# A change to a kernel

A Trainium2 kernel in raw Bass. Each change is traced through the code before it is run; then its result is given, and at the end why.

## The inputs

From the reference program:

~~~python
kernel_name = 'mk_recurrent_d2_jaxref_r8_7c6531'
~~~

The reference program's inputs, by name, type and shape:

~~~text
L0_attn_qkv: float32 [1, 2048, 128]
L0_attn_Wq: float32 [128, 128]
L0_attn_bq: float32 [128]
L0_attn_Wk: float32 [128, 32]
L0_attn_bk: float32 [32]
L0_attn_Wv: float32 [128, 32]
L0_attn_bv: float32 [32]
L0_attn_Wo: float32 [128, 128]
L0_attn_bo: float32 [128]
L0_attn_slopes: float32 [16]
L0_ffn_norm_weight: float32 [128]
L0_ffn_router_weight: float32 [16, 128]
L0_ffn_router_bias: float32 [16]
L0_ffn_fc1_weight: float32 [16, 512, 128]
L0_ffn_fc1_bias: float32 [16, 512]
L0_ffn_fc2_weight: float32 [16, 128, 512]
L0_ffn_fc2_bias: float32 [16, 128]
L1_attn_W_rvk: float32 [384, 128]
L1_attn_W_out: float32 [128, 128]
L1_attn_time_decay: float32 [128]
L1_attn_time_first: float32 [128]
L1_ffn_gate_w: float32 [128, 8]
L1_ffn_gate_b: float32 [8]
L1_ffn_w1: float32 [8, 128, 512]
L1_ffn_b1: float32 [8, 512]
L1_ffn_w2: float32 [8, 512, 128]
L1_ffn_b2: float32 [8, 128]
L1_ffn_ws1: float32 [128, 512]
L1_ffn_bs1: float32 [512]
L1_ffn_ws2: float32 [512, 128]
L1_ffn_bs2: float32 [128]
~~~

## The kernel

This version passes the check below. Parts that the changes do not touch are left out, as marked.

~~~python
import concourse.bass as bass
import numpy as np
from concourse import mybir
from contextlib import ExitStack
F32, BF16, U32 = mybir.dt.float32, mybir.dt.bfloat16, mybir.dt.uint32
ALU, ACT, AX = mybir.AluOpType, mybir.ActivationFunctionType, mybir.AxisListType
T, D, P = 2048, 128, 128
TT = T // P
QC = 512
NCH = T // QC
TPC = QC // P
EPS = 1e-5
H, KVH, DH = 16, 4, 8
G = H // KVH
SCALE = float(DH) ** -0.5
BLK = 32
BIAS_ROWS = 8
KROWS = 3 * BLK
HIDDEN = -1e30
E0, F0 = 16, 512
CAP = T // E0
FT = F0 // P
TAB = D + E0
ACCW = D + 1
E1, F1 = 8, 512
LOWEST = -3.0e38
BATCH = 4
TOPK_FROM, TOPK_EVERY, EXPERT_STEPS = 24, 4, 1
NEG_BIG = -1e38
def schedule():
    chunks = [(g, c) for g in range(KVH) for c in (range(NCH) if g % 2 == 0 else reversed(range(NCH)))]
    max_units, first_max = [], [0]
    quads = []
    for k, (g, c) in enumerate(chunks):
        max_units += [(k, j, a, kc) for j in range(G) for a in range(TPC) for kc in range(c + 1)]
        first_max.append(len(max_units))
        quads += [(k, kt) for kt in range(TPC * (c + 1))]
    n_chunks, n_max = len(chunks), len(max_units)
    order, side, done, turned = [], [], 0, 0
    late = []
    topk = [("topk", i) for i in range(3 * CAP // 8)]
    experts = [("gather", e) for e in range(BATCH)]
    for b in range(E0 // BATCH):
        es = range(BATCH * b, BATCH * (b + 1))
        for e in es:
            experts += [("fc1", e), ("take", e), ("hidden", e)]
        experts.append(("gelu", b))
        for e in es:
            experts += [("fc2", e), ("y", e), ("scatter", e)]
            if e + BATCH < E0:
                experts.append(("gather", e + BATCH))
    experts += [("wT", 0), ("f0", 0), ("silu0", 0)]
    early = [("v", c) for c in range(NCH)] + [("route", 0), ("probs", 0)] + [("routeT", i) for i in range(NCH)]
    free = {"gather", "scatter"}
    def emit_max(n):
        nonlocal done, turned
        for _ in range(min(n, n_max - done)):
            order.append(("max", done))
            done += 1
            if topk and done > TOPK_FROM and (done - TOPK_FROM) % TOPK_EVERY == 0:
                order.append(topk.pop(0))
                if not topk:
                    order.append(("token_of", 0))
            if done % 2 == 0 and early:
                order.append(early.pop(0))
            if turned < n_chunks and done == min(first_max[turned + 1] + 5, n_max):
                order.append(("turn_max", turned))
                turned += 1
    emit_max(first_max[1] + 12)
    n_exp = 0
    for m, (k, kt) in enumerate(quads):
# ... lines 72 to 78 left out
            n_exp += 1
            share = (kt * G + j + 1) / (size * G)
            emit_max(int(start_done + (need - start_done) * share) - done)
        if m:
            order.append(("pv", m - 1))
        for at, step in list(late):
            if at <= m:
                order.append(step)
                late.remove((at, step))
        if not topk and experts:
            for _ in range(EXPERT_STEPS):
                while experts and experts[0][0] in free:
                    order.append(experts.pop(0))
                if experts:
                    order.append(experts.pop(0))
# ... lines 94 to 100 left out
MAX_BANKS = (0, 1, 7)
SIDE = ("v", "route", "turn_max", "turn_out", "routeT", "token_of", "fc1", "take", "hidden", "fc2", "y", "wT", "attnT", "s0", "xn1")
def two_layers(nc, x_d, Wq_d, bq_d, Wk_d, bk_d, Wv_d, bv_d, Wo_d, bo_d, slopes_d, nw_d, rw_d, rb_d, fc1_d, fc1b_d,
               fc2_d, fc2b_d, Wrvk_d, Wout_d, decay_d, first_d, gw_d, gb_d, w1_d, b1_d, w2_d, b2_d, ws1_d, bs1_d,
               ws2_d, bs2_d, out_d):
    chunks, max_units, quads, order = schedule()
    side_at = {step: i + 1 for i, step in enumerate(s for s in order if s[0] in SIDE)}
    last_max = {max_units[n][0]: n for n in range(len(max_units))}
    last_quad = {k: m for m, (k, kt) in enumerate(quads)}
    NK = len(chunks)
    with ExitStack() as ctx:
        def sb(name, shape, dt=F32):
            return ctx.enter_context(nc.sbuf_tensor(name, shape, dt))
        def sem(name):
            return ctx.enter_context(nc.semaphore(name))
        def scratch(name, shape, dt=F32):
            return nc.dram_tensor(name, shape, dt, kind="Internal").ap()
        bank = [ctx.enter_context(nc.psum_tensor(f"bank{i}", [P, QC], F32)) for i in range(8)]
        q_parts_d = scratch("q_parts_d", (NCH, 3, D, QC), BF16)
        k_parts_d = scratch("k_parts_d", (NCH, 3, KVH * DH, QC), BF16)
        bias_d = scratch("bias_d", (NCH, 6, 3, H, QC), BF16)
        rows_d = scratch("rows_d", (4, T), BF16)
        table_d = scratch("table_d", (T, TAB))
        sums_d = scratch("sums_d", (T, ACCW))
        q_stack = sb("q_stack", [P, NCH, H, QC], BF16)
        k_stack = sb("k_stack", [P, KVH, T], BF16)
        x = sb("x", [P, TT, D])
        xn = sb("xn", [P, TT, D])
        xnT = sb("xnT", [P, T])
        v_aug = sb("v_aug", [P, TT, KVH, BLK])
        arena = sb("arena", [P, 16384])
        routeT = sb("routeT", [P, TT * ACCW])
# ... lines 133 to 147 left out
        rb_rows = sb("rb_rows", [P, E0])
# ... lines 149 to 151 left out
        ident = sb("ident", [P, P])
# ... lines 153 to 159 left out
        var_eps = sb("var_eps", [P, TT])
        rstd = sb("rstd", [P, TT])
        minus_half = sb("minus_half", [P, TT])
        mean_sq = sb("mean_sq", [P, TT])
        rrms = sb("rrms", [P, TT])
        logits = sb("logits", [P, TT, E0])
        probs = sb("probs", [P, TT, E0])
        row_max = sb("row_max", [P, TT])
        row_sum = sb("row_sum", [P, TT])
        top8 = sb("top8", [E0, 8])
        top_at = sb("top_at", [E0, CAP], U32)
        top_at_f = sb("top_at_f", [E0, CAP])
        token_of = sb("token_of", [CAP, E0], U32)
        part_max = sb("part_max", [P, 3, G, TPC, NCH])
        neg_max = sb("neg_max", [P, 2, G * TPC])
        max_part = sb("max_part", [G * TPC, 2, 3, P], BF16)
        max_rest = sb("max_rest", [G * TPC, 2, P])
        out_rec = sb("out_rec", [P, TPC, G])
        gates1 = sb("gates1", [P, TT, E1])
# ... lines 179 to 190 left out
        def part(lo, *shape):
            n = int(np.prod(shape))
            v = arena[:, lo:lo + n]
            return v if len(shape) == 1 else v.rearrange("p (a b) -> p a b", a=shape[0])
        q_f, q_rest = part(0, 2, QC), part(1024, 2, QC)
        q_part = part(2048, 1536).bitcast(BF16).rearrange("p (i a t) -> p i a t", i=2, a=3)
        KD = KVH * DH
# ... lines 198 to 203 left out
        NP = 8
# ... lines 205 to 221 left out
        PP = lay1[:, 9216:9216 + T + 1]
        AA = lay1[:, 11272:11272 + T + 1]
        BB = lay1[:, 13328:13328 + T + 1]
        r_T, k_T = lay1k[:, 0:T], lay1k[:, T:2 * T]
        NHS = 8
# ... lines 227 to 237 left out
        slope_b = sb("slope_b", [H, 3], BF16)
        slope_f = sb("slope_f", [H, 3])
        i_hi, hi_f = routeT[0:H, 0:TT], routeT[0:H, TT:4 * TT].rearrange("p (a b) -> p a b", a=3)
        i_lo, lo_f = routeT[0:H, 128:256], routeT[0:H, 1280:1664].rearrange("p (a b) -> p a b", a=3)
        hi_b = routeT[0:H, 384:432].bitcast(BF16).rearrange("p (n a b) -> p n a b", n=2, a=3)
        lo_b = routeT[0:H, 512:896].bitcast(BF16).rearrange("p (n a b) -> p n a b", n=2, a=3)
        const_rows = routeT[0:TT, 1024:1280].bitcast(BF16).rearrange("p (n b) -> p n b", n=4)
        x_in = [sem(f"x_in{i}") for i in range(NCH)]
        wqk_in = sem("wqk_in")
        weights_in = sem("weights_in")
        ident_ready = sem("ident_ready")
        positions_ready = sem("positions_ready")
        consts_ready = sem("consts_ready")
# ... lines 251 to 270 left out
        logits_ready = sem("logits_ready")
# ... lines 272 to 285 left out
        neg_max_ready = sem("neg_max_ready")
        max_rows_in = [sem(f"max_rows_in{i}") for i in range(2)]
        exp_ps = sem("exp_ps")
        probsT_ready = sem("probsT_ready")
        pv_done = sem("pv_done")
        out_sb_ready = sem("out_sb_ready")
        top_ready = sem("top_ready")
        side_ps = sem("side_ps")
        side_read = sem("side_read")
        fc1_in = [sem(f"fc1_in{i}") for i in range(2)]
        fc2_in = [sem(f"fc2_in{i}") for i in range(2)]
        fc2b_in = sem("fc2b_in")
        taken_in = [sem(f"taken_in{i}") for i in range(BATCH)]
        gelu0_ready = sem("gelu0_ready")
        scattered = sem("scattered")
# ... lines 301 to 334 left out
        N_WEIGHTS = 17
        @block.sync
        def _(sp):
            x_v = x_d[0].rearrange("(a p) d -> p a d", p=P)
            def load_x(i):
                sp.dma_start(x[:, TPC * i:TPC * (i + 1), :], x_v[:, TPC * i:TPC * (i + 1), :]).then_inc(x_in[i], 16)
# ... lines 341 to 353 left out
            NB = E0 * FT
# ... lines 355 to 399 left out
            def load_fc1(e):
                sp.dma_start(fc1_raw[:, e % 2, :].rearrange("p (a d) -> p a d", a=FT),
                             fc1_d[e].rearrange("(a p) d -> p a d", p=P)).then_inc(fc1_in[e % 2], 16)
            def load_fc2(e):
                sp.dma_start(fc2_raw[:, e % 2, :], fc2_d[e]).then_inc(fc2_in[e % 2], 16)
# ... lines 405 to 407 left out
            for kind, n in order:
                if kind == "turn_max":
                    g, c = chunks[n]
                    sp.wait_ge(side_read, side_at[kind, n])
                    for i, r in enumerate((6, 7, BLK + 6)):
                        sp.dma_start(q_stack[r:r + 1, c, G * g:G * (g + 1), :].rearrange("o h (a b) -> o (h a) b", b=P),
                                     max_part[:, n % 2, i, :]).then_inc(max_rows_in[n % 2], 16)
                elif kind == "fc1" and n + 2 < E0:
                    sp.wait_ge(side_ps, side_at[kind, n])
                    load_fc1(n + 2)
                elif kind == "fc2" and n + 2 < E0:
                    sp.wait_ge(side_ps, side_at[kind, n])
                    load_fc2(n + 2)
                elif kind == "y" and n == E0 - 1:
                    sp.dma_start(wrvk_raw, Wrvk_d.rearrange("(a p) c -> p a c", p=P)).then_inc(wT_in, 16)
                    sp.dma_start(wout_raw, Wout_d).then_inc(wT_in, 16)
# ... lines 424 to 440 left out
        def _(pool):
            steps = [0]
            def link(ins):
                steps[0] += 1
                ins.then_inc(pool_step, 1)
                pool.wait_ge(pool_step, steps[0])
            def inverse_root(out, in_, ts=slice(0, TT)):
                link(pool.tensor_scalar(var_eps[:, ts], in_, EPS, None, ALU.add))
                return pool.tensor_tensor(out, var_eps[:, ts], minus_half[:, ts], ALU.pow)
            def positions(out, step, mult):
                return pool.iota(out, pattern=[[step, out.shape[1]]], base=0, channel_multiplier=mult,
                                 allow_small_or_imprecise_dtypes=True)
            link(pool.memset(ident[:, :], 0.0))
            pool.affine_select(out=ident[:, :], in_=ident[:, :], compare_op=ALU.not_equal, fill=1.0, base=0,
                               pattern=[[-1, P]], channel_multiplier=1).then_inc(ident_ready, 1)
            positions(i_hi, P, 0)
            positions(i_lo, 1, 0).then_inc(positions_ready, 1)
            pool.memset(minus_half[:, :], -0.5)
            for n in range(NCH):
# ... lines 460 to 468 left out
                elif n == 1:
# ... lines 470 to 473 left out
                    pool.affine_select(out=hide_k[:, :], in_=hide_k[:, :], compare_op=ALU.is_ge, fill=HIDDEN, base=0,
                                       pattern=[[1, P]], channel_multiplier=-1)
                    pool.tensor_copy(ident_b[:, :], ident[:, :]).then_inc(consts_ready, 1)
                elif n == 2:
                    pool.wait_ge(const_rows_out, 16)
                    for a in range(3):
# ... lines 480 to 482 left out
                        pool.dma_start(k_stack[r + 2:r + 8, :, :],
                                       rows_d[2:3, :].unsqueeze(1).broadcast_to([6, KVH, T])).then_inc(const_in, 16)
                        pool.dma_start(q_stack[r + 6:r + 8, :, :, :].rearrange("r c h t -> r (c h) t"),
                                       rows_d[3:4, 0:QC].unsqueeze(1).broadcast_to([2, NCH * H, QC])
# ... lines 487 to 490 left out
            link(pool.tensor_tensor(mean_sq[:, :], mv[:, :, 1], rstd[:, :], ALU.mult))
            link(pool.tensor_tensor(mean_sq[:, :], mean_sq[:, :], rstd[:, :], ALU.mult))
            inverse_root(rrms[:, :], mean_sq[:, :]).then_inc(rrms_ready, 1)
            pool.memset(ones_row[:, :], 1.0)
            pool.memset(combine[:, :, :], 1.0)
            positions(iota8[:, :], 1, 0)
            link(pool.memset(zeros[:, :], 0.0))
            pool.dma_start(sums_d.rearrange("(a p) w -> p a w", p=P),
                           zeros[:, :].unsqueeze(1).broadcast_to([P, TT, ACCW])).then_inc(sums_zero, 16)
            pool.wait_ge(weights_in, 16 * N_WEIGHTS)
            pool.wait_ge(xn_ready, TT)
            pool.wait_ge(rrms_ready, 1)
            link(pool.tensor_tensor(x_route, xn[:, :, :], nw_rows[:, :].unsqueeze(1).broadcast_to([P, TT, D]),
# ... lines 504 to 508 left out
            pool.dma_start(table_v[:, :, 0:D], x_route).then_inc(table_out, 16)
            pool.wait_ge(probs_ready, 1)
            pool.dma_start(table_v[:, :, D:TAB], probs[:, :, :]).then_inc(table_out, 16)
            pool.wait_ge(table_out, 32)
            pool.wait_ge(sums_zero, 16)
            for kind, n in order:
                if kind == "gather":
                    pool.wait_ge(side_read, side_at["token_of", 0] if n < BATCH else side_at["y", n - BATCH])
                    pool.indirect_dma_start(
                        taken[:, n % BATCH, :], None, table_d,
                        bass.IndirectOffsetOnAxis(ap=token_of[:, n:n + 1], axis=0)).then_inc(taken_in[n % BATCH], 16)
                elif kind == "scatter":
                    pool.wait_ge(side_read, side_at["y", n])
                    if n:
                        pool.wait_ge(scattered, 16 * n)
                    pool.indirect_dma_start(
                        sums_d, bass.IndirectOffsetOnAxis(ap=token_of[:, n:n + 1], axis=0), weighted[:, n % 2, :], None,
                        compute_op=ALU.add).then_inc(scattered, 16)
                elif kind == "s0":
                    ts = slice(TPC * n, TPC * (n + 1))
# ... lines 529 to 531 left out
        def _(act):
            steps = [0]
            def link(ins):
                steps[0] += 1
                ins.then_inc(act_step, 1)
                act.wait_ge(act_step, steps[0])
            def bias_hi(c):
                if c >= 2:
                    act.wait_ge(bias_out[c - 2], 32)
                for n in range(2):
                    last = act.activation(
                        hi_w[:, c % 2, n].rearrange("h a (i t) -> h a i t", i=TPC),
                        hi_b[:, n, :, TPC * c:TPC * (c + 1)].unsqueeze(3).broadcast_to([H, 3, TPC, P]), ACT.Copy)
                last.then_inc(hi_ready, 1)
            for c in range(NCH):
                act.wait_ge(turned_ps, c + 1)
# ... lines 548 to 552 left out
                for out in (q_f[:, c % 2, :], q_part[:, c % 2, 0, :]):
                    last = act.activation(out, bank[2 + c % 2][:, :], ACT.Identity, bias=bqs[:, :], scale=SCALE)
                last.then_inc(q_f_ready, 1)
                act.wait_ge(k_ps, c + 1)
                for out in (k_f[:, c % 2, :], k_part[:, c % 2, 0, :]):
                    last = act.activation(out, bank[4 + c % 2][0:KD, :], ACT.Identity, bias=bk[:, :])
                last.then_inc(k_f_ready, 1)
                if c == 0:
                    act.wait_ge(bias_tables, 1)
                    for n in range(2):
                        act.activation(shared[:, n], slope_b[:, :].unsqueeze(2).broadcast_to([H, 3, QC]), ACT.Copy)
                    for n in range(2):
                        last = act.activation(shared[:, 2 + n].rearrange("h a (i t) -> h a i t", i=TPC),
                                              lo_b[:, n].unsqueeze(2).broadcast_to([H, 3, TPC, P]), ACT.Copy)
                    last.then_inc(shared_ready, 1)
                bias_hi(c)
            act.wait_ge(bias_turned, 2)
# ... lines 570 to 573 left out
            act.wait_ge(const_rows_out, 16)
            def evacuate(kind, n, out, in_):
                act.wait_ge(side_ps, side_at[kind, n])
                act.activation(out, in_, ACT.Copy).then_inc(side_read, 1)
            for kind, n in order:
                if kind == "exp":
# ... lines 580 to 586 left out
                elif kind == "pv" and n == last_quad[quads[n][0]]:
                    k = quads[n][0]
                    act.wait_ge(pv_done, n + 1)
                    if k >= 2:
                        act.wait_ge(side_ps, side_at["turn_out", k - 2])
                    act.activation(out_sb[:, k % 2, :], bank[5][:, :], ACT.Copy).then_inc(out_sb_ready, 1)
                elif kind == "route":
                    act.wait_ge(shifted_ready, 1)
                    act.activation(probs[:, :, :], probs[:, :, :], ACT.Exp).then_inc(exp0_ready, 1)
                elif kind == "routeT":
                    evacuate(kind, n, routeT[0:E0, QC * n:QC * (n + 1)], bank[6][0:E0, :])
                elif kind == "fc1":
                    evacuate(kind, n, fc1T, bank[6][:, :])
                elif kind == "fc2":
                    evacuate(kind, n, fc2T, bank[6][:, :])
                elif kind == "take":
                    evacuate(kind, n, takenT, bank[6][:, 0:CAP])
                elif kind == "gelu":
                    act.wait_ge(side_read, side_at["hidden", BATCH * (n + 1) - 1])
                    act.activation(hidden0, hidden0, ACT.Gelu).then_inc(gelu0_ready, 1)
                elif kind == "silu0":
# ... lines 608 to 649 left out
        def _(dve):
            steps = [0]
            def link(ins):
                steps[0] += 1
                ins.then_inc(dve_step, 1)
                dve.wait_ge(dve_step, steps[0])
            def settle(s, n):
                dve.wait_ge(s, n)
            def stats(tiles):
                for t in tiles:
                    last = dve.bn_stats(bn[:, t, :], x[:, t, :])
                link(last)
                for t in tiles:
                    last = dve.bn_aggr(mv[:, t, :], bn[:, t, :])
                last.then_inc(stats_ready, 1)
            def normalise(tiles):
                for t in tiles:
                    dve.tensor_scalar(xn[:, t, :], x[:, t, :], mv[:, t, 0:1], rstd[:, t:t + 1], ALU.subtract, ALU.mult
                                      ).then_inc(xn_ready, 1)
# ... lines 669 to 677 left out
            for i_f, f, b in ((i_hi, hi_f, hi_b), (i_lo, lo_f, lo_b)):
# ... lines 679 to 682 left out
                last = dve.scalar_tensor_tensor(b[:, 1], f, -1.0, b[:, 0], ALU.mult, ALU.subtract)
            last.then_inc(bias_tables, 1)
            dve.wait_ge(wqk_in, 64)
            dve.tensor_copy(Wqp[:, :].rearrange("i (d h) -> i d h", h=H), Wq[:, :].rearrange("i (h d) -> i d h", h=H))
            dve.tensor_copy(Wkp[:, :].rearrange("i (d g) -> i d g", g=KVH),
                            Wk[:, :].rearrange("i (g d) -> i d g", g=KVH))
            dve.tensor_scalar(bqs[:, :], bq[:, :], SCALE, None, ALU.mult).then_inc(bqs_ready, 1)
            def parts(c):
                i = c % 2
# ... lines 692 to 700 left out
                for f, rest, out in qk:
                    last = dve.tensor_tensor(out[:, i, 2, :], rest[:, i, :], out[:, i, 1, :], ALU.subtract)
                last.then_inc(parts_ready, 1)
            for c in range(NCH):
                if c < NCH - 1:
# ... lines 706 to 710 left out
                    parts(c - 1)
            parts(NCH - 1)
            dve.wait_ge(weights_in, 16 * N_WEIGHTS)
            dve.wait_ge(bias_turned, 1)
            dve.tensor_scalar(rwT[:, :], bank[6][:, 0:E0], nw_col[:, :], None, ALU.mult).then_inc(rwT_ready, 1)
            over_tiles = lambda v, n: v.unsqueeze(2).broadcast_to([P, TT, n])
            routes = routeT[0:E0, 0:T]
            for kind, n in order:
                if kind == "max":
                    k, j, a, kc = max_units[n]
                    c = chunks[k][1]
                    w = min(QC, P * (TPC * c + a + 1) - QC * kc)
                    dve.wait_ge(max_ps, n + 1)
                    dve.reduce_max(part_max[:, k % 3, j, a, kc:kc + 1], bank[MAX_BANKS[n % 3]][:, 0:w], AX.X).then_inc(max_read, 1)
                    if n == last_max[k]:
                        settle(max_read, n + 1)
                        dve.tensor_reduce(
                            neg_max[:, k % 2, :],
                            part_max[:, k % 3, :, :, 0:c + 1].rearrange("p j t c -> p (j t) c"),
                            AX.X, ALU.max, negate=True).then_inc(neg_max_ready, 1)
                elif kind == "turn_max":
                    dve.wait_ge(side_ps, side_at[kind, n])
                    if n >= 2:
                        dve.wait_ge(max_rows_in[n % 2], 48 * (n // 2))
# ... lines 735 to 738 left out
                    dve.tensor_tensor(max_part[:, n % 2, 2, :], max_rest[:, 0, :], max_part[:, n % 2, 1, :],
                                      ALU.subtract).then_inc(side_read, 1)
                elif kind == "turn_out":
                    g, c = chunks[n]
                    turned = bank[6][:, :].rearrange("p (a j r) -> p a j r", a=TPC, j=G)
                    dve.wait_ge(side_ps, side_at[kind, n])
                    link(dve.reciprocal(out_rec[:, :, :], turned[:, :, :, DH]))
                    tok = out_tok[:, TPC * c:TPC * (c + 1), G * DH * g:G * DH * (g + 1)]
                    dve.tensor_tensor(tok.rearrange("p a (j d) -> p a j d", j=G), turned[:, :, :, 0:DH],
                                      out_rec[:, :, :].unsqueeze(3).broadcast_to([P, TPC, G, DH]), ALU.mult
                                      ).then_inc(side_read, 1)
                elif kind == "v":
                    dve.wait_ge(v_aug_cleared, 1)
                    dve.wait_ge(side_ps, side_at[kind, n])
                    dve.tensor_tensor(v_aug[:, TPC * n:TPC * (n + 1), :, 0:DH],
                                      bank[6][:, 0:TPC * KD].rearrange("p (a g d) -> p a g d", a=TPC, g=KVH),
                                      bv_rows[:, :, :].unsqueeze(1).broadcast_to([P, TPC, KVH, DH]), ALU.add
                                      ).then_inc(side_read, 1)
                elif kind == "route":
                    dve.wait_ge(rrms_ready, 1)
                    dve.wait_ge(side_ps, side_at[kind, n])
                    dve.tensor_tensor(logits[:, :, :], bank[6][:, 0:TT * E0].rearrange("p (a e) -> p a e", a=TT),
                                      over_tiles(rrms[:, :], E0), ALU.mult).then_inc(side_read, 1)
                    settle(side_read, side_at[kind, n])
                    dve.tensor_tensor(logits[:, :, :], logits[:, :, :],
                                      rb_rows[:, :].unsqueeze(1).broadcast_to([P, TT, E0]), ALU.add
                                      ).then_inc(logits_ready, 1)
                    settle(logits_ready, 1)
                    link(dve.tensor_reduce(row_max[:, :], logits[:, :, :], AX.X, ALU.max))
                    dve.tensor_tensor(probs[:, :, :], logits[:, :, :], over_tiles(row_max[:, :], E0), ALU.subtract
                                      ).then_inc(shifted_ready, 1)
                elif kind == "probs":
                    dve.wait_ge(exp0_ready, 1)
                    link(dve.tensor_reduce(row_sum[:, :], probs[:, :, :], AX.X, ALU.add))
                    link(dve.reciprocal(row_sum[:, :], row_sum[:, :]))
                    dve.tensor_tensor(probs[:, :, :], probs[:, :, :], over_tiles(row_sum[:, :], E0), ALU.mult
                                      ).then_inc(probs_ready, 1)
                elif kind == "topk":
                    if n == 0:
                        dve.wait_ge(side_read, side_at["routeT", NCH - 1])
                    r = n // 3
                    if n % 3 == 0:
                        link(dve.max(top8[:, :], routes))
                    elif n % 3 == 1:
                        link(dve.max_index(top_at[:, 8 * r:8 * (r + 1)], top8[:, :], routes))
                    else:
                        link(dve.match_replace(routes, top8[:, :], routes, LOWEST))
                    if n == 3 * CAP // 8 - 1:
                        dve.tensor_copy(top_at_f[:, :], top_at[:, :]).then_inc(top_ready, 1)
                elif kind == "token_of":
                    dve.wait_ge(side_ps, side_at[kind, n])
                    dve.tensor_copy(token_of[:, :], bank[6][:, 0:E0]).then_inc(side_read, 1)
                elif kind == "hidden":
                    dve.wait_ge(side_ps, side_at[kind, n])
                    dve.tensor_tensor(hidden0[:, n % BATCH, :].rearrange("p (a t) -> p a t", a=FT),
                                      bank[6][:, :].rearrange("p (a t) -> p a t", a=FT),
                                      hid_bias[:, FT * n:FT * (n + 1)].unsqueeze(2).broadcast_to([P, FT, P]), ALU.add
                                      ).then_inc(side_read, 1)
                elif kind == "y":
                    dve.wait_ge(side_ps, side_at[kind, n])
                    if n >= 2:
                        dve.wait_ge(scattered, 16 * (n - 1))
                    gate = taken[:, n % BATCH, D + n:D + n + 1]
                    dve.tensor_copy(weighted[:, n % 2, D:D + 1], gate)
                    dve.tensor_scalar(weighted[:, n % 2, 0:D], bank[6][:, 0:D], gate, None, ALU.mult
                                      ).then_inc(side_read, 1)
                elif kind == "f0":
                    dve.wait_ge(sums_in, 16)
# ... lines 807 to 812 left out
                elif kind == "s0":
                    ts = slice(TPC * n, TPC * (n + 1))
                    if n == NCH - 1:
                        dve.wait_ge(silu0_ready, 1)
                    dve.wait_ge(side_ps, side_at[kind, n])
                    dve.tensor_tensor(xn[:, ts, :], bank[6][:, :].rearrange("p (a d) -> p a d", a=TPC),
                                      bo_rows[:, :].unsqueeze(1).broadcast_to([P, TPC, D]), ALU.add
                                      ).then_inc(side_read, 1)
                    settle(side_read, side_at[kind, n])
                    silu0 = routeT[:, QC * n:QC * (n + 1)].rearrange("p (a d) -> p a d", a=TPC)
# ... lines 823 to 851 left out
            link(dve.tensor_tensor(hot[:, 1, :, :], hot[:, 1, :, :], over_tiles(sm1[:, 3, :], E1), ALU.mult))
            dve.tensor_tensor(combine[:, :, 0:E1], hot[:, 0, :, :], hot[:, 1, :, :], ALU.add).then_inc(combine_ready, 1)
            settle(combine_ready, 1)
            for i in range(NCH):
# ... lines 856 to 884 left out
            for n, (e, c) in enumerate(units1):
# ... lines 886 to 889 left out
                for a in range(TPC):
                    t = TPC * c + a
                    s = combine[:, t, e:e + 1]
                    last = dve.scalar_tensor_tensor(moe_t[:, t, :], y[:, P * a:P * (a + 1)], s, moe_t[:, t, :],
                                                    ALU.mult, ALU.add)
                last.then_inc(y1_read, 1)
                settle(y1_read, n + 1)
            for _ in mixing:
                pass
            dve.wait_ge(silu1_ready, 1)
            for i in range(NCH):
                ts = slice(TPC * i, TPC * (i + 1))
                dve.wait_ge(s1_ps, i + 1)
                link(dve.tensor_tensor(xn[:, ts, :], bank[i][:, :].rearrange("p (a d) -> p a d", a=TPC),
                                       moe_t[:, ts, :], ALU.mult))
                dve.tensor_tensor(x[:, ts, :], x[:, ts, :], xn[:, ts, :], ALU.add).then_inc(x2_ready, 1)
        @block.tensor
        def _(pe):
            pe.wait_ge(ident_ready, 1)
            for c in range(NCH):
# ... lines 910 to 921 left out
                ts = slice(QC * c, QC * (c + 1))
                pe.matmul(bank[2 + c % 2][:, :], Wqp[:, :], xnT[:, ts], start=True, stop=True).then_inc(q_ps, 1)
                pe.matmul(bank[4 + c % 2][0:KD, :], Wkp[:, :], xnT[:, ts], start=True, stop=True).then_inc(k_ps, 1)
            pe.wait_ge(weights_in, 16 * N_WEIGHTS)
            pe.transpose(bank[6][:, 0:E0], rw[:, :], ident[0:E0, 0:E0]).then_inc(bias_turned, 1)
            nb = hid_bias_in.shape[0]
            pe.transpose(bank[7][:, 0:nb], hid_bias_in[:, :], ident[0:nb, 0:nb]).then_inc(bias_turned, 1)
            pe.wait_ge(q_f_ready, NCH)
            pe.wait_ge(k_f_ready, NCH)
# ... lines 931 to 934 left out
            def side(kind, n):
                if side_at[kind, n] > 1:
                    pe.wait_ge(side_read, side_at[kind, n] - 1)
                out = bank[6]
                if kind == "turn_max":
# ... lines 940 to 950 left out
                elif kind == "route":
                    for t in range(TT):
                        mm = pe.matmul(out[:, E0 * t:E0 * (t + 1)], xnT[:, P * t:P * (t + 1)], rwT[:, :],
                                       start=True, stop=True)
                elif kind == "routeT":
                    pe.wait_ge(logits_ready, 1)
                    for a in range(TPC):
                        mm = pe.transpose(out[0:E0, P * a:P * (a + 1)], logits[:, TPC * n + a, :], ident[:, :])
                elif kind == "token_of":
                    pe.wait_ge(top_ready, 1)
                    mm = pe.transpose(out[:, 0:E0], top_at_f[:, :], ident[0:E0, 0:E0])
                elif kind in ("fc1", "fc2"):
                    raw, there = (fc1_raw, fc1_in) if kind == "fc1" else (fc2_raw, fc2_in)
                    pe.wait_ge(there[n % 2], 16 * (n // 2 + 1))
                    for a in range(FT):
                        mm = pe.transpose(out[:, P * a:P * (a + 1)], raw[:, n % 2, P * a:P * (a + 1)], ident[:, :])
                elif kind == "take":
                    pe.wait_ge(taken_in[n % BATCH], 16 * (n // BATCH + 1))
                    mm = pe.transpose(out[:, 0:CAP], taken[:, n % BATCH, 0:D], ident[:, :])
                elif kind == "hidden":
# ... lines 971 to 973 left out
                elif kind == "y":
                    if n == 0:
                        pe.wait_ge(fc2b_in, 16)
                    if n % BATCH == 0:
                        pe.wait_ge(gelu0_ready, n // BATCH + 1)
                    pe.matmul(out[:, 0:D], ones_row[:, :], fc2b[:, D * n:D * (n + 1)], start=True, stop=False)
                    for a in range(FT):
# ... lines 981 to 1000 left out
            for kind, n in order:
# ... lines 1002 to 1044 left out
                elif kind in SIDE:
                    side(kind, n)
            pe.wait_ge(side_read, len(side_at))
            for t in range(TT):
                mm = pe.matmul(bank[6][:, E1 * t:E1 * (t + 1)], xnT[:, P * t:P * (t + 1)], gw[:, :],
# ... lines 1050 to 1052 left out
            for n in range(3):
                for i in range(NCH):
# ... lines 1055 to 1057 left out
                    pe.matmul(bank[4 + i % 2][:, :], wT[:, (2, 1, 0)[n], :], xnT[:, QC * i:QC * (i + 1)],
                              start=True, stop=True).then_inc(rvk_ps, 1)
            pe.wait_ge(combine_ready, 1)
            for i in range(NCH):
# ... lines 1062 to 1076 left out
            def second(n):
                e, c = units1[n]
                w = w2[:, FT * e:FT * (e + 1), :] if e < E1 else ws2
                pe.wait_ge(hid1_ready, FT * (n + 1))
                if n >= 2:
                    pe.wait_ge(y1_read, n - 1)
                for t in range(TPC):
                    for a in range(FT):
                        mm = pe.matmul(bank[4 + n % 2][:, P * t:P * (t + 1)],
                                       hid1[:, (n * FT + a) % NHS, P * t:P * (t + 1)], w[:, a, :],
                                       start=(a == 0), stop=(a == FT - 1))
                mm.then_inc(y1_ps, 1)
            for n, (e, c) in enumerate(units1):
                w = w1[:, e, :] if e < E1 else ws1
                for a in range(FT):
# ... lines 1092 to 1094 left out
                    pe.matmul(bank[u % 4][:, :], w[:, P * a:P * (a + 1)], xnT[:, QC * c:QC * (c + 1)],
                              start=True, stop=True).then_inc(hid1_ps, 1)
                if n:
                    second(n - 1)
# ... lines 1099 to 1106 left out
_INS = ['L0_attn_qkv', 'L0_attn_Wq', 'L0_attn_bq', 'L0_attn_Wk', 'L0_attn_bk', 'L0_attn_Wv', 'L0_attn_bv', 'L0_attn_Wo',
# ... lines 1108 to 1111 left out
_OUTS = [((1, T, D), 'float32')]
def kernel(**inputs):
# ... lines 1114 to 1119 left out
    for name in _INS:
        a = _np.ascontiguousarray(inputs[name])
        arrays[f"in_{name}_dram"] = a
        args.append(nc.dram_tensor(f"in_{name}_dram", a.shape, _mybir.dt.from_np(a.dtype), kind="ExternalInput").ap())
    for i, (shape, dtype) in enumerate(_OUTS):
        dt = _mybir.dt.from_np(_np.dtype(dtype))
        args.append(nc.dram_tensor(f"out_{i}_dram", shape, dt, kind="ExternalOutput").ap())
# ... lines 1127 to 1131 left out
~~~

## The check

Each version is built for the chip and then run in the instruction-level simulator with its race detector on. The run must end, and the outputs must be finite and agree with the reference within bounds. A version can fail by a data race, a semaphore race, a deadlock, NaN or inf, wrong values, a read of memory that it has not written, or a refusal by the build. The simulator fills memory that was never written with NaN and refuses most reads of bytes that still belong to an earlier tile.

## Change 1, to the kernel above

~~~diff
--- before.py
+++ after.py
@@ -25,7 +25,8 @@
 E1, F1 = 8, 512
 LOWEST = -3.0e38
 BATCH = 4
-TOPK_FROM, TOPK_EVERY, EXPERT_STEPS = 24, 4, 1
+ROUNDS = CAP // 8
+TOPK_FROM, TOPK_EVERY, EXPERT_STEPS = 20, 3, 1
 NEG_BIG = -1e38
 def schedule():
     chunks = [(g, c) for g in range(KVH) for c in (range(NCH) if g % 2 == 0 else reversed(range(NCH)))]
@@ -38,7 +39,8 @@
     n_chunks, n_max = len(chunks), len(max_units)
     order, side, done, turned = [], [], 0, 0
     late = []
-    topk = [("topk", i) for i in range(3 * CAP // 8)]
+    topk = ([("segment", i) for i in range(3 * ROUNDS)] + [("candidates", 0)] + [None] * 3
+            + [("topk", i) for i in range(3 * ROUNDS)] + [("token_of", 0)])
     experts = [("gather", e) for e in range(BATCH)]
     for b in range(E0 // BATCH):
         es = range(BATCH * b, BATCH * (b + 1))
@@ -50,7 +52,7 @@
             if e + BATCH < E0:
                 experts.append(("gather", e + BATCH))
     experts += [("wT", 0), ("f0", 0), ("silu0", 0)]
-    early = [("v", c) for c in range(NCH)] + [("route", 0), ("probs", 0)] + [("routeT", i) for i in range(NCH)]
+    early = [("v", c) for c in range(NCH)] + [("route", 0), ("probs", 0)] + [("routeT", 0)]
     free = {"gather", "scatter"}
     def emit_max(n):
         nonlocal done, turned
@@ -58,9 +60,9 @@
             order.append(("max", done))
             done += 1
             if topk and done > TOPK_FROM and (done - TOPK_FROM) % TOPK_EVERY == 0:
-                order.append(topk.pop(0))
-                if not topk:
-                    order.append(("token_of", 0))
+                step = topk.pop(0)
+                if step:
+                    order.append(step)
             if done % 2 == 0 and early:
                 order.append(early.pop(0))
             if turned < n_chunks and done == min(first_max[turned + 1] + 5, n_max):
@@ -121,6 +123,8 @@
         bias_d = scratch("bias_d", (NCH, 6, 3, H, QC), BF16)
         rows_d = scratch("rows_d", (4, T), BF16)
         table_d = scratch("table_d", (T, TAB))
+        cand_val_d = scratch("cand_val_d", (E0, NCH, CAP))
+        cand_at_d = scratch("cand_at_d", (E0 * NCH * CAP, 1), U32)
         sums_d = scratch("sums_d", (T, ACCW))
         q_stack = sb("q_stack", [P, NCH, H, QC], BF16)
         k_stack = sb("k_stack", [P, KVH, T], BF16)
@@ -163,12 +167,20 @@
         mean_sq = sb("mean_sq", [P, TT])
         rrms = sb("rrms", [P, TT])
         logits = sb("logits", [P, TT, E0])
+        by_place = sb("by_place", [P, TPC, NCH, E0])
         probs = sb("probs", [P, TT, E0])
         row_max = sb("row_max", [P, TT])
         row_sum = sb("row_sum", [P, TT])
-        top8 = sb("top8", [E0, 8])
+        top8 = sb("top8", [NCH * E0, 8])
         top_at = sb("top_at", [E0, CAP], U32)
         top_at_f = sb("top_at_f", [E0, CAP])
+        past = sb("past", [E0, CAP])
+        segment_f = sb("segment_f", [E0, CAP])
+        list_start = sb("list_start", [E0, 1])
+        row_of = sb("row_of", [CAP, E0], U32)
+        segment_of = sb("segment_of", [CAP, E0])
+        in_segment = sb("in_segment", [CAP, E0], U32)
+        token_f = sb("token_f", [CAP, E0])
         token_of = sb("token_of", [CAP, E0], U32)
         part_max = sb("part_max", [P, 3, G, TPC, NCH])
         neg_max = sb("neg_max", [P, 2, G * TPC])
@@ -241,6 +253,10 @@
         i_lo, lo_f = routeT[0:H, 128:256], routeT[0:H, 1280:1664].rearrange("p (a b) -> p a b", a=3)
         hi_b = routeT[0:H, 384:432].bitcast(BF16).rearrange("p (n a b) -> p n a b", n=2, a=3)
         lo_b = routeT[0:H, 512:896].bitcast(BF16).rearrange("p (n a b) -> p n a b", n=2, a=3)
+        by_segment = routeT[0:NCH * E0, 0:QC]
+        cand_val = routeT[0:NCH * E0, QC:QC + CAP]
+        cand_at = routeT[0:NCH * E0, QC + CAP:QC + 2 * CAP].bitcast(U32)
+        routes = routeT[0:E0, 768:768 + NCH * CAP]
         const_rows = routeT[0:TT, 1024:1280].bitcast(BF16).rearrange("p (n b) -> p n b", n=4)
         x_in = [sem(f"x_in{i}") for i in range(NCH)]
         wqk_in = sem("wqk_in")
@@ -289,6 +305,11 @@
         probsT_ready = sem("probsT_ready")
         pv_done = sem("pv_done")
         out_sb_ready = sem("out_sb_ready")
+        cands_ready = sem("cands_ready")
+        cands_out = sem("cands_out")
+        cands_in = sem("cands_in")
+        list_start_ready = sem("list_start_ready")
+        in_segment_in = sem("in_segment_in")
         top_ready = sem("top_ready")
         side_ps = sem("side_ps")
         side_read = sem("side_read")
@@ -412,6 +433,13 @@
                     for i, r in enumerate((6, 7, BLK + 6)):
                         sp.dma_start(q_stack[r:r + 1, c, G * g:G * (g + 1), :].rearrange("o h (a b) -> o (h a) b", b=P),
                                      max_part[:, n % 2, i, :]).then_inc(max_rows_in[n % 2], 16)
+                elif kind == "candidates":
+                    sp.wait_ge(cands_ready, 1)
+                    sp.dma_start(cand_val_d.rearrange("e s r -> s e r"), cand_val).then_inc(cands_out, 16)
+                    sp.dma_start(cand_at_d.rearrange("(e s r) o -> s e (r o)", e=E0, s=NCH), cand_at
+                                 ).then_inc(cands_out, 16)
+                    sp.wait_ge(cands_out, 32)
+                    sp.dma_start(routes, cand_val_d.rearrange("e s r -> e (s r)")).then_inc(cands_in, 16)
                 elif kind == "fc1" and n + 2 < E0:
                     sp.wait_ge(side_ps, side_at[kind, n])
                     load_fc1(n + 2)
@@ -494,6 +522,8 @@
             pool.memset(ones_row[:, :], 1.0)
             pool.memset(combine[:, :, :], 1.0)
             positions(iota8[:, :], 1, 0)
+            pool.iota(list_start[:, :], pattern=[[0, 1]], base=0, channel_multiplier=NCH * CAP,
+                      allow_small_or_imprecise_dtypes=True).then_inc(list_start_ready, 1)
             link(pool.memset(zeros[:, :], 0.0))
             pool.dma_start(sums_d.rearrange("(a p) w -> p a w", p=P),
                            zeros[:, :].unsqueeze(1).broadcast_to([P, TT, ACCW])).then_inc(sums_zero, 16)
@@ -512,8 +542,19 @@
             pool.wait_ge(table_out, 32)
             pool.wait_ge(sums_zero, 16)
             for kind, n in order:
-                if kind == "gather":
-                    pool.wait_ge(side_read, side_at["token_of", 0] if n < BATCH else side_at["y", n - BATCH])
+                if kind == "token_of":
+                    pool.wait_ge(side_read, side_at["token_of", 0])
+                    for e in range(E0):
+                        pool.indirect_dma_start(
+                            in_segment[:, e:e + 1], None, cand_at_d,
+                            bass.IndirectOffsetOnAxis(ap=row_of[:, e:e + 1], axis=0)).then_inc(in_segment_in, 16)
+                    pool.wait_ge(in_segment_in, 16 * E0)
+                    link(pool.tensor_copy(token_f[:, :], in_segment[:, :]))
+                    link(pool.tensor_tensor(token_f[:, :], token_f[:, :], segment_of[:, :], ALU.add))
+                    link(pool.tensor_copy(token_of[:, :], token_f[:, :]))
+                elif kind == "gather":
+                    if n >= BATCH:
+                        pool.wait_ge(side_read, side_at["y", n - BATCH])
                     pool.indirect_dma_start(
                         taken[:, n % BATCH, :], None, table_d,
                         bass.IndirectOffsetOnAxis(ap=token_of[:, n:n + 1], axis=0)).then_inc(taken_in[n % BATCH], 16)
@@ -594,7 +635,7 @@
                     act.wait_ge(shifted_ready, 1)
                     act.activation(probs[:, :, :], probs[:, :, :], ACT.Exp).then_inc(exp0_ready, 1)
                 elif kind == "routeT":
-                    evacuate(kind, n, routeT[0:E0, QC * n:QC * (n + 1)], bank[6][0:E0, :])
+                    evacuate(kind, n, by_segment, bank[6][0:NCH * E0, :])
                 elif kind == "fc1":
                     evacuate(kind, n, fc1T, bank[6][:, :])
                 elif kind == "fc2":
@@ -714,7 +755,6 @@
             dve.wait_ge(bias_turned, 1)
             dve.tensor_scalar(rwT[:, :], bank[6][:, 0:E0], nw_col[:, :], None, ALU.mult).then_inc(rwT_ready, 1)
             over_tiles = lambda v, n: v.unsqueeze(2).broadcast_to([P, TT, n])
-            routes = routeT[0:E0, 0:T]
             for kind, n in order:
                 if kind == "max":
                     k, j, a, kc = max_units[n]
@@ -760,10 +800,10 @@
                     dve.tensor_tensor(logits[:, :, :], bank[6][:, 0:TT * E0].rearrange("p (a e) -> p a e", a=TT),
                                       over_tiles(rrms[:, :], E0), ALU.mult).then_inc(side_read, 1)
                     settle(side_read, side_at[kind, n])
-                    dve.tensor_tensor(logits[:, :, :], logits[:, :, :],
-                                      rb_rows[:, :].unsqueeze(1).broadcast_to([P, TT, E0]), ALU.add
-                                      ).then_inc(logits_ready, 1)
-                    settle(logits_ready, 1)
+                    link(dve.tensor_tensor(logits[:, :, :], logits[:, :, :],
+                                           rb_rows[:, :].unsqueeze(1).broadcast_to([P, TT, E0]), ALU.add))
+                    dve.tensor_copy(by_place[:, :, :, :],
+                                    logits[:, :, :].rearrange("p (s a) e -> p a s e", a=TPC)).then_inc(logits_ready, 1)
                     link(dve.tensor_reduce(row_max[:, :], logits[:, :, :], AX.X, ALU.max))
                     dve.tensor_tensor(probs[:, :, :], logits[:, :, :], over_tiles(row_max[:, :], E0), ALU.subtract
                                       ).then_inc(shifted_ready, 1)
@@ -773,21 +813,43 @@
                     link(dve.reciprocal(row_sum[:, :], row_sum[:, :]))
                     dve.tensor_tensor(probs[:, :, :], probs[:, :, :], over_tiles(row_sum[:, :], E0), ALU.mult
                                       ).then_inc(probs_ready, 1)
-                elif kind == "topk":
-                    if n == 0:
-                        dve.wait_ge(side_read, side_at["routeT", NCH - 1])
-                    r = n // 3
+                elif kind in ("segment", "topk"):
+                    if kind == "segment":
+                        rows, values, found = NCH * E0, by_segment, cand_at
+                        if n == 0:
+                            dve.wait_ge(side_read, side_at["routeT", 0])
+                    else:
+                        rows, values, found = E0, routes, top_at
+                        if n == 0:
+                            dve.wait_ge(cands_in, 16)
+                    now = slice(8 * (n // 3), 8 * (n // 3 + 1))
+                    best = cand_val[:, now] if kind == "segment" else top8[0:rows, :]
                     if n % 3 == 0:
-                        link(dve.max(top8[:, :], routes))
+                        last = dve.max(best, values)
                     elif n % 3 == 1:
-                        link(dve.max_index(top_at[:, 8 * r:8 * (r + 1)], top8[:, :], routes))
+                        last = dve.max_index(found[:, now], best, values)
                     else:
-                        link(dve.match_replace(routes, top8[:, :], routes, LOWEST))
-                    if n == 3 * CAP // 8 - 1:
-                        dve.tensor_copy(top_at_f[:, :], top_at[:, :]).then_inc(top_ready, 1)
+                        last = dve.match_replace(values, best, values, LOWEST)
+                    if n < 3 * ROUNDS - 1:
+                        link(last)
+                    elif kind == "segment":
+                        last.then_inc(cands_ready, 1)
+                    else:
+                        link(last)
+                        dve.wait_ge(list_start_ready, 1)
+                        link(dve.tensor_copy(top_at_f[:, :], top_at[:, :]))
+                        link(dve.tensor_scalar(segment_f[:, :], top_at_f[:, :], float(CAP), float(QC), ALU.is_ge,
+                                               ALU.mult))
+                        for i in range(2, NCH):
+                            link(dve.tensor_scalar(past[:, :], top_at_f[:, :], float(CAP * i), float(QC), ALU.is_ge,
+                                                   ALU.mult))
+                            link(dve.tensor_tensor(segment_f[:, :], segment_f[:, :], past[:, :], ALU.add))
+                        dve.tensor_scalar(top_at_f[:, :], top_at_f[:, :], list_start[:, :], None, ALU.add
+                                          ).then_inc(top_ready, 1)
                 elif kind == "token_of":
                     dve.wait_ge(side_ps, side_at[kind, n])
-                    dve.tensor_copy(token_of[:, :], bank[6][:, 0:E0]).then_inc(side_read, 1)
+                    dve.tensor_copy(row_of[:, :], bank[6][:, 0:E0])
+                    dve.tensor_copy(segment_of[:, :], bank[6][:, E0:2 * E0]).then_inc(side_read, 1)
                 elif kind == "hidden":
                     dve.wait_ge(side_ps, side_at[kind, n])
                     dve.tensor_tensor(hidden0[:, n % BATCH, :].rearrange("p (a t) -> p a t", a=FT),
@@ -955,10 +1017,13 @@
                 elif kind == "routeT":
                     pe.wait_ge(logits_ready, 1)
                     for a in range(TPC):
-                        mm = pe.transpose(out[0:E0, P * a:P * (a + 1)], logits[:, TPC * n + a, :], ident[:, :])
+                        mm = pe.transpose(out[0:NCH * E0, P * a:P * (a + 1)],
+                                          by_place[:, a, :, :].rearrange("p s e -> p (s e)"),
+                                          ident[:, :])
                 elif kind == "token_of":
                     pe.wait_ge(top_ready, 1)
-                    mm = pe.transpose(out[:, 0:E0], top_at_f[:, :], ident[0:E0, 0:E0])
+                    pe.transpose(out[:, 0:E0], top_at_f[:, :], ident[0:E0, 0:E0])
+                    mm = pe.transpose(out[:, E0:2 * E0], segment_f[:, :], ident[0:E0, 0:E0])
                 elif kind in ("fc1", "fc2"):
                     raw, there = (fc1_raw, fc1_in) if kind == "fc1" else (fc2_raw, fc2_in)
                     pe.wait_ge(there[n % 2], 16 * (n // 2 + 1))
~~~

### Trace

**Step 1. The hunks in order.**
- Constants: `ROUNDS` = 16; topk pace goes from 24/4 to 20/3.
- `schedule`: the list becomes 48 segment, candidates, 3 `None`, 48 topk, token_of; `routeT` shrinks from four side steps to one.
- DRAM: `cand_val_d` (16,4,128) and `cand_at_d` (8192,1) U32.
- SBUF: `by_place`, `past`, `segment_f`, `list_start`, `row_of`, `segment_of`, `in_segment`, `token_f`; `top8` grows to 64 rows.
- Views of `routeT`: `by_segment`, `cand_val`, `cand_at`, `routes`.
- Semaphores: `cands_ready`, `cands_out`, `cands_in`, `list_start_ready`, `in_segment_in`.
- SP: two stores, a wait, one load.
- Pool: the `list_start` iota; 16 gathers and three ops at token_of.
- ACT: one evacuation of 64 rows.
- DVE: the `by_place` copy, two search stages, index arithmetic, two evacuations.
- PE: four transposes into 64 rows of bank 6; two transposes for token_of.

**Step 2. List and pace.** The list has 48+1+3+48+1 = 101 entries. The first pops at done = 23, the last at 20+303 = 323. `n_max` is 4·16·10 = 640, so the list empties. `early` gives route at done 10, probs at 12, routeT at 14, all before segment 0 at 23. The last segment is at 164, candidates at 167, topk 0 at 179. token_of is popped last, and experts start only under `if not topk`, so every gather follows token_of.

**Step 3. Transposed layout.** `"p (s a) e -> p a s e"` makes `by_place[p,a,s,e]` = `logits[p,4s+a,e]`. The transpose of slice a is [128,64] to [64,128] at columns 128a. Row 16s+e, column 128a+p is therefore token 512s+128a+p. Four times 128 fp32 columns fill exactly one bank. The `by_place` copy increments `logits_ready`, for which PE waits. The copy reads `logits` behind a link. Its neighbour, the `row_max` reduce, also only reads `logits`, so the removed `settle(logits_ready, 1)` is covered by that link.

**Step 4. Overlays in `routeT`, 2064 columns wide.** `by_segment` is 0:512, `cand_val` 512:640, `cand_at` 640:768, `routes` 768:1280. The four are disjoint. Can `lo_b` (512:896) or `const_rows` (1024:1280) still be in use? ACT reads `lo_b` and `hi_b` before its order loop and waits `const_rows_out` there. The evacuation's `side_read` comes later on that FIFO engine, and DVE segment 0 waits `side_at["routeT", 0]`. SP's load of `routes` follows `cands_ready`, which follows that wait. Closed.

**Step 5. Segment stage.** For n = 0,1,2: `max` writes `cand_val[:,0:8]`, `max_index` writes `cand_at[:,0:8]`, `match_replace` changes `by_segment`; each is linked. A middle trip, n = 24, uses columns 64:72. At n = 47 `match_replace` increments `cands_ready`; the writers of columns 120:128 (n = 45, 46) were linked. Nothing later reads that last `by_segment` write as candidates. Keeping 128 per segment cannot drop any of the global top 128.

**Step 6. SP transfers.** The stores pair [4,16,128] in DRAM with [64,128] in SBUF: element order s, e, r matches row 16s+e on both. Does the rank difference matter? The printed turn_max DMA pairs [1,16,128] with [16,128], so unequal rank is taken there, though that case splits no leading dim. The Trainium skill warns about SBUF patterns whose later dims step partitions; here the SBUF side as written keeps partitions in dim 0. `cands_out` must reach 32, both full counts, before the load. The load gives `routes[e, 128s+r]`, and DVE topk 0 waits `cands_in` 16. A small doubt remains on how the builder matches the split.

**Step 7. Final stage arithmetic.** The index is 128s+r. `is_ge` times 512 for thresholds 128, 256, 384 sums to 512s; every write and reuse of `past` is linked. `list_start` is 512e from an iota, waited by `list_start_ready`. `top_at_f` becomes 512e+128s+r, at most 8191, exact in fp32, and equals the flat row of `cand_at_d`. `segment_f` is finished before `top_ready`. Its operands all start at partition 0.

**Step 8. token_of.** Two transposes write columns 0:16 and 16:32 of bank 6. The second may clear bits, but the PSUM page of the Trainium skill says data stays. DVE copies both, the second with the single `side_read` increment, so the count in `side_at` holds. Pool waits for it, issues 16 gathers into separate columns and waits the full 256. `cand_at_d` was complete through `cands_out` 32, `cands_in`, `top_ready`, `side_ps`, `side_read`. The three Pool ops are linked and touch no PSUM. They give 512s plus the place in the segment, the token. Gathers follow on the same queue after the link wait.

**Step 9. Waits across engines.** PE at token_of waits for DVE topk 47; DVE needs maxima earlier in `order`. DVE topk 0 needs SP candidates, which needs segment 47. SP's earlier turn_max steps need earlier side steps. All follow one list, so these form no cycle.

**Step 10. Do the experts now end too late?** Non-free expert steps number 4·21+3 = 87, one per quad. The old list emptied at done = 216, the new one at 323. If maxima run to about `first_max[k+2]+12` during chunk k, 216 falls near quad 35 and 323 near quad 71. silu0 moves from about quad 121 to about 157 of 160. DVE's `s0` for n = 3 waits `silu0_ready`, and chunk (3,3) ends at quad 135. Should s0(3) be placed in `order` before silu0, DVE would block ahead of f0 and ACT could not proceed. The lines that place `s0` and flush leftover experts (94 to 100) and the pacing lines (72 to 78) are left out, so neither reading can be settled. The printed lines show no cycle.

**Step 11. Space and legality.** Growth is about 2.3 KiB per partition. The printed large tensors sum to 188,480 bytes, and hidden ones prevent a total. The transposes have fp32 input and output. DVE reads one PSUM operand per instruction.

**Step 12. Weighing.** Index mapping, overlays and handshakes all close. The riskiest new access is the gather from `cand_at_d`, closed by `sp.wait_ge(cands_out, 32)` and the chain to Pool's `side_read` wait. The main remaining risk is a deadlock from the later expert steps, then a refusal over space or DMA shapes. The forecast is a pass with moderate confidence.

Verdict before the run: it passes the check (chance of passing: 66 in 100).

### Result

The version deadlocked.

~~~text
DeadlockException: Deadlock detected!
simulate(): machine quiescent with 42 timeline(s) still parked — deadlock:
  core 0 I-2457: parked on SemWait { wait: SyncWait { sync_type: semaphore, id: 156, ant_name: Some("exp_ps"), wait_mode: sem_ge_imm, wait_value: Some(561), wait_reg: None }, receive_overhead_ns: 4 }
  core 0 I-267: parked on SemWait { wait: SyncWait { sync_type: semaphore, id: 167, ant_name: Some("side_read"), wait_mode: sem_ge_imm, wait_value: Some(109), wait_reg: None }, receive_overhead_ns: 0 }
  core 0 I-5082: parked on SemWait { wait: SyncWait { sync_type: semaphore, id: 181, ant_name: Some("silu0_ready"), wait_mode: sem_ge_imm, wait_value: Some(1), wait_reg: None }, receive_overhead_ns: 11 }
  core 0 I-554: parked on SemWait { wait: SyncWait { sync_type: semaphore, id: 109, ant_name: Some("stats_ready"), wait_mode: sem_ge_imm, wait_value: Some(5), wait_reg: None }, receive_overhead_ns: 35 }
  core 0 I-9724: parked on SemWait { wait: SyncWait { sync_type: semaphore, id: 167, ant_name: Some("side_read"), wait_mode: sem_ge_imm, wait_value: Some(101), wait_reg: None }, receive_overhead_ns: 29 }
[cut]
~~~

## Trying a fix

Step 10 names this fault. The wait for `silu0_ready` 1 is DVE's at `s0` 3; `exp_ps` 561 is 4·140+1, so ACT stands at quad 140, before `silu0` near quad 157. `TOPK_EVERY` 3 must shrink so that the longer list empties near the old 216 maxima.

~~~diff
--- before.py
+++ after.py
@@ -27,5 +27,5 @@
 BATCH = 4
 ROUNDS = CAP // 8
-TOPK_FROM, TOPK_EVERY, EXPERT_STEPS = 20, 3, 1
+TOPK_FROM, TOPK_EVERY, EXPERT_STEPS = 20, 2, 1
 NEG_BIG = -1e38
 def schedule():
~~~

The 101 entries now empty at 20+202 = 222 maxima instead of 323. Experts likely start near quad 37, and their 87 steps that are not free put `silu0` near quad 124, before chunk (3,3) ends at quad 135. The first segment falls at 22, still after `routeT` at 14, and both searches keep their order and waits. The remaining risk is a race or wrong value behind the deadlock, since the experts never ran to the end. Chance of passing: 85 in 100.

The patched version passed the check.

The run confirms that the shorter pace removes the deadlock and that the outputs then agree; it was not run on a chip. The patch cures the order with no added wait, but gives up the change's pace of one search entry in three maxima. Its margin is still a count, and where `s0` enters `late` rests on left-out lines. The printed `if at <= m:` may be another place to mend, by holding every `s0` step, together with the `attnT` and `xn1` steps, until `silu0` is in `order`.

## Why change 1 failed

DVE, PE and ACT each walk the shared `order` and block at a wait. A consumer placed before its producer deadlocks when the producer's engine needs later work from the engine that is blocked. Here DVE stops at `s0` 3 before its `side_read` increment, the next `side` step of PE waits for that increment, and ACT waits for `exp_ps` from PE before it can reach `silu0`. Before the change, the list that emptied at 216 maxima put `silu0` near quad 121, ahead of the end of chunk (3,3). The Trainium skill's page on hangs names unsatisfiable semaphore waits as a cause, so a chip would hang too (not run there).

The trace in hindsight. Step 10 found the right place and then left it open with "The printed lines show no cycle". Its own figures, `silu0` near quad 157 against a chunk that ends at 135, already leaned to a deadlock. The printed `if at <= m:` releases late steps by quad number, with no look at `experts`, so nothing there holds `s0` back.

Step 9 gives an unsound reason: "All follow one list, so these form no cycle". The waits that it names do close, but it did not check the waits for what the delayed expert steps produce, and walking one list is no proof when a consumer can stand before its producer in it. Step 12 ranked the deadlock first among the risks and still forecast a pass, and its claim that the handshakes "all close" is false for `silu0_ready`. The step counts 101, 323 and 87 hold. The patched version, which changes only the pace, passed, so steps 3 to 8 on layout, overlays and index arithmetic reached the right result.

To carry over. When a change lengthens or repaces one stream of a shared issue order, compute where its last step lands and compare that with every consumer placed by a different counter, here `silu0` against the `s0` that waits `silu0_ready`.
